# A change to a kernel

A Trainium2 kernel in raw Bass. Each change is traced through the code before it is run; then its result is given, and at the end why.

## The kernel

This version passes the check below. Parts that the changes do not touch are left out, as marked.

~~~python
from contextlib import ExitStack
import numpy as np
import concourse.bass as bass
from concourse import mybir
F32 = mybir.dt.float32
BF16 = mybir.dt.bfloat16
I32 = mybir.dt.int32
ALU = mybir.AluOpType
ACT = mybir.ActivationFunctionType
AX = mybir.AxisListType
P = 128
B, S, D = 64, 128, 128
# ... lines 13 to 16 left out
GT = GB * S
EPS = 1e-5
MASK = (125.0, 61.0 * 2 ** 17, 9.0 * 2 ** 9)
class Count:
    def __init__(self, sem, per):
        self.sem, self.per = sem, per
    def at(self, t, j=0):
        v = t * self.per + j
        return max(v, 0) if isinstance(v, int) else v
class Chain:
    def __init__(self, sem):
        self.sem, self.base, self.n = sem, 0, 0
# ... lines 29 to 33 left out
def looped(eng, sem, turns, per, prologue, body, tail):
# ... lines 35 to 43 left out
    assert chain.n == per, chain.n
# ... lines 45 to 49 left out
def attention(nc, const, banks, tag, x_in, x_out, wq, wk, wv, wo, scale, bq=None, bk=None, bv=None, bo=None,
# ... lines 51 to 70 left out
    elif ln is not None:
# ... lines 72 to 75 left out
    uses = sorted(slot, key=lambda u: slot[u])
    NU = len(uses)
    nu = {u: n for n, u in enumerate(uses)}
# ... lines 79 to 84 left out
    with ExitStack() as st:
        def sb(name, shape, dt=F32):
            return st.enter_context(nc.sbuf_tensor(f"{tag}_{name}", shape, dt))
        def sem(name, per=1):
            return Count(nc.alloc_semaphore(f"{tag}_{name}"), per)
        dram_q = nc.dram_tensor(f"{tag}_q_parts", (2, PARTS, P, GT), BF16, kind="Internal").ap()
        dram_k = nc.dram_tensor(f"{tag}_k_parts", (2, sum(K_TIMES), P, kt), BF16, kind="Internal").ap()
# ... lines 92 to 154 left out
        zeros = half_pow[:, 0:1].unsqueeze(1).to_broadcast([P, H, GT // 2])
# ... lines 156 to 167 left out
        def _(sp):
            def load_w(dst, src):
                sp.dma_start(dst, src).then_inc(s_w.sem, 16)
            def load_weights():
                if ln is not None:
                    for j, t in enumerate(ln):
                        load_w(lnw[:, j, :], t.rearrange("(a d) -> a d", a=1).to_broadcast([P, D]))
                for j, t in enumerate((wq, wk, wv, wo)):
                    load_w(w[:, j, :], t)
                for j, t in enumerate((bq, bk)):
                    if t is not None:
                        load_w(bqk[:, j:j + 1], t.rearrange("(d a) -> d a", a=1))
                if rms:
                    for j, t in enumerate(rms):
                        load_w(bqk[:, j:j + 1], t)
                if bv is not None:
                    load_w(bvb[:], bv.rearrange("(a d) -> a d", a=1).to_broadcast([P, D]))
                if bo is not None:
                    load_w(bob[:], bo.rearrange("(a d) -> a d", a=1).to_broadcast([P, D]))
# ... lines 187 to 199 left out
            def save_parts(g, par):
# ... lines 201 to 206 left out
                for part, times in enumerate(K_TIMES):
                    save(dram_k[par, at:at + times], qp[:, 1, part:part + 1, 0:kt].to_broadcast([P, times, kt]))
                    at += times
            def fill_stack(g, par):
                if isinstance(g, int) and g == 1:
# ... lines 212 to 257 left out
        def _(pe):
# ... lines 259 to 293 left out
            def scores(i, lb, c):
# ... lines 295 to 300 left out
                if mask is not None:
                    o = bankS[c % 2][:, 0:4 * sk].rearrange("p (h k) -> p h k", h=4)
                    for part in range(2):
                        pe.matmul(o, hide[:, part, :], hidden[:, l, q, :].unsqueeze(1).to_broadcast([P, 4, S2]),
# ... lines 305 to 356 left out
            def out(b):
                pe.wait_ge(s_oT.sem, s_oT.at(b + 1))
                pe.wait_ge(s_r.sem, s_r.at(b))
                if gate is None:
                    pe.wait_ge(s_nmT.sem, s_nmT.at(min(b + 4, B) if isinstance(b, int) else b + 4))
# ... lines 362 to 410 left out
        def _(act):
# ... lines 412 to 421 left out
            def prep(u, g, par):
# ... lines 423 to 433 left out
                if u in ("q", "k", "qn", "kn"):
# ... lines 435 to 440 left out
                    elif bias is not None:
# ... lines 442 to 517 left out
        def _(dve):
# ... lines 519 to 540 left out
            def front_scale(v, ch, g, par):
                v.wait_ge(s_xs.sem, s_xs.at(g + 1))
                v.sem_inc(s_xpfree.sem, 1)
                v.tensor_tensor(xn[:], xn[:], lnw[:, 0, :].unsqueeze(1).to_broadcast([P, GB, D]), ALU.mult).then_inc(s_xm.sem, 1)
            def front_shift(v, ch, g, par):
                v.wait_ge(s_xm.sem, s_xm.at(g + 1))
                v.tensor_tensor(xn[:], xn[:], lnw[:, 1, :].unsqueeze(1).to_broadcast([P, GB, D]), ALU.add).then_inc(s_xn.sem, 1)
# ... lines 548 to 560 left out
            def rms_norm(v, ch, g, t):
# ... lines 562 to 564 left out
                v.tensor_tensor(q4, q4, ms[:, 2, t, :].rearrange("p (b h) -> p b h", h=H).unsqueeze(2).to_broadcast([P, GB, DH, H]), ALU.mult).then_inc(s_qn.sem, 1)
# ... lines 566 to 574 left out
            def value_rows(v, ch, g, par):
# ... lines 576 to 578 left out
                if bv is not None:
                    ins = v.tensor_tensor(vS[0:sk, par], src, bvb[0:sk, :].unsqueeze(1).to_broadcast([sk, GB, D]), ALU.add)
# ... lines 581 to 587 left out
            if ln is not None:
                work += list(zip(norm_at, (front_stats, front_norm, front_scale, front_shift)))
# ... lines 590 to 624 left out
            def weighted(v, ch, b, lm):
# ... lines 626 to 632 left out
                v.tensor_tensor(heads(on[:]), o[:, :, 0:DH], rden[:].unsqueeze(2).to_broadcast([P, H, DH]),
# ... lines 634 to 691 left out
            def turn(v, ch, i):
                first, last = isinstance(i, int) and i == 0, isinstance(i, int) and i == TURNS - 1
# ... lines 694 to 708 left out
        def _(pool):
# ... lines 710 to 771 left out
            def gated(b, lm, c, loaded):
# ... lines 773 to 776 left out
                pool.tensor_tensor(ws, ws, gp[:, lm // GB, lm % GB, :].unsqueeze(1).to_broadcast([P, 4, S2]), ALU.mult).then_inc(s_pg.sem, 1)
            def step(i, lb, c, live):
# ... lines 779 to 784 left out
                if c == 1 and lb % GB == 0 and bo is not None and live(1):
# ... lines 786 to 788 left out
                    pool.tensor_tensor(xr[:, l], xr[:, l], bob[:].unsqueeze(1).to_broadcast([P, GB, D]), ALU.add).then_inc(s_xb.sem, 1)
# ... lines 790 to 815 left out
def experts(nc, const, banks, x, x1, y, a):
# ... lines 817 to 828 left out
    with ExitStack() as st:
        def sb(name, shape, dt=F32):
            return st.enter_context(nc.sbuf_tensor(f"moe_{name}", shape, dt))
        def sem(name, per=1):
            return Count(nc.alloc_semaphore(f"moe_{name}"), per)
        rows_in = nc.dram_tensor("moe_rows_in", (SORTED * P, DN), F32, kind="Internal").ap()
        results = nc.dram_tensor("moe_results", (B * S + SORTED * P, D), F32, kind="Internal").ap()
# ... lines 836 to 901 left out
        def _(sp):
# ... lines 903 to 915 left out
            sp.dma_start(gbs[:], gb.rearrange("(a e) -> a e", a=1).to_broadcast([P, E])).then_inc(s_wf.sem, 16)
            for n, t in enumerate((g_, b_)):
# ... lines 918 to 926 left out
            load_w(b2s[:].rearrange("p e d -> p (e d)"), b2.rearrange("e d -> (e d)").rearrange("(a n) -> a n", a=1).to_broadcast([P, E * D]))
# ... lines 928 to 958 left out
        def _(pe):
# ... lines 960 to 1023 left out
            def turn(i, last=False):
                for l in range(2):
                    q = 2 * i + l
                    for j in range(GB):
                        if j + 1 < GB:
                            mids(q, l, j + 1)
                        elif not (last and l):
# ... lines 1031 to 1109 left out
        def _(dve):
# ... lines 1111 to 1129 left out
            def choose():
# ... lines 1131 to 1136 left out
                every = lambda t: t.unsqueeze(1).to_broadcast([P, TILES, E])
                each = lambda t: t.unsqueeze(2).to_broadcast([P, TILES, E])
# ... lines 1139 to 1145 left out
            def route():
# ... lines 1147 to 1156 left out
                count = upto[:, :, TILES - 1:TILES].to_broadcast([P, E, TILES])
                then(dve.tensor_tensor(place[:], count, full[:].unsqueeze(1).to_broadcast([P, E, TILES]), ALU.is_gt))
# ... lines 1159 to 1164 left out
                then(dve.tensor_tensor(place[:], place[:], used[:, 3, :].unsqueeze(2).to_broadcast([P, E, TILES]), ALU.add))
                then(dve.tensor_tensor(each(place[:]), each(place[:]), chosen, ALU.mult))
                then(dve.tensor_reduce(row[:].rearrange("p g b -> p (g b)"), all_experts(place[:]), AX.X, ALU.add))
                then(dve.tensor_tensor(of[:], used[0:1, 1, :].unsqueeze(1).to_broadcast([1, SORTED, E]),
                                       number[0:1, :].unsqueeze(2).to_broadcast([1, SORTED, E]), ALU.is_le))
# ... lines 1170 to 1297 left out
                        pool.indirect_dma_start(rows_in, bass.IndirectOffsetOnAxis(ix[:, l, b:b + 1], 0), hs[:, l, b, :], None).then_inc(s_sc[l].sem, 16)
            with pool.Fori(0, QTURNS) as i:
                for l in range(2):
                    pool.wait_ge(s_to.sem, s_to.at(2 * i + l + 1))
                    pool.sem_inc(s_step, 1)
                    for b in range(GB):
                        pool.wait_ge(s_ye.sem, s_ye.at(GB * (2 * i + l) + b + 1))
                        pool.sem_inc(s_step, 1)
                        pool.indirect_dma_start(results, bass.IndirectOffsetOnAxis(ixo[:, l, b:b + 1], 0), ye[:, l, b, :], None).then_inc(s_sy[l].sem, 16)
            def add(i, k):
                g = LOADS * i + k
                pool.wait_ge(s_co[k].sem, s_co[k].at(i + 1))
                pool.sem_inc(s_step, 1)
                pool.tensor_tensor(flat(xs[:, g]), flat(xs[:, g]), flat(x1s[:, g]), ALU.add).then_inc(s_fin[0].sem, 1)
            def close(i, first=False):
                for k in range(0, LOADS, 2):
                    add(i, k)
                    for l in range(2):
                        if not first or k:
                            powers(s_fvar, s_fpw, s_fpow, LOADS * i + k - 2 + l, l)
            close(0, first=True)
            with pool.Fori(1, NG // LOADS) as i:
                close(i)
            for l in range(2):
                powers(s_fvar, s_fpw, s_fpow, NG - 2 + l, l)
def mamba(nc, const, banks, x, y, a):
    DI, NS, RANK, CK, NC = 256, 16, 8, 4, 2
# ... lines 1325 to 1330 stand in the diff
    FAR = 1e28
    A_MIN = 1e-25
    ident, half_pow = const["ident"], const["half_pow"]
    pre = ("fw_", "bw_")
    def par_(name):
        return a["L0_attn_" + name]
    ORDER = {6: (["xT", "o", "c1", "z1", "dt0", "m0"], ["xT", "c1", "z1", "dt0", "o"]),
             7: (["c0", "z0", "xd", "dt1", "yT", "m1"], ["f", "c0", "z0", "xd", "dt1"])}
    PREP, FF = ("xT", "c0", "c1", "z0", "z1", "xd", "dt0", "dt1"), ("yT", "m0", "m1", "f")
    def happens(g, d, name):
        if name in PREP:
            return 2 * g + d < 2 * NG - 1
        return g >= 1 or (name == "o" and d == 1)
    place = {}
    for k in (6, 7):
        n = 0
        for name in ORDER[k][1]:
            if name in PREP:
                place[-1, 1, name] = (k, n)
                n += 1
        for g in range(NG + 1):
            for d in range(2):
                for name in ORDER[k][d]:
                    if happens(g, d, name) and not (g == NG and d == 1 and name == "o"):
                        place[g, d, name] = (k, n)
                        n += 1
    def use(g, d, name):
        if isinstance(g, int):
# ... lines 1359 to 1361 left out
    def use_first(name):
        return place[-1, 1, name]
    PE_AT = ({0: ["xT"], 2: ["o:0"], 3: ["c0:0", "c0:1"], 5: ["c0:2"], 7: ["o:1", "c0:3"], 8: ["o:2"], 10: ["z0"], 11:
              ["c1:0", "c1:1", "c1:2", "c1:3"], 14: ["z1", "xd:0", "xd:1"], 17: ["dt0"], 18: ["dt1"], 22: ["yT:0"],
              23: ["yT:1"], 27: ["m0"], 28: ["m1"]},
             {0: ["xT", "f:0"], 1: ["f:1"], 3: ["c1:0", "c0:0"], 4: ["c1:1", "c1:2"], 6: ["c0:1"], 7: ["c1:3"], 8:
              ["c0:2"], 9: ["c0:3"], 12: ["z0"], 14: ["z1", "xd:0", "xd:1"], 17: ["dt0"], 18: ["dt1"], 21: ["o:0"],
              22: ["o:1", "o:2"]})
    ACT_AT = ({2: ["xT"], 10: ["c0"], 11: ["o"], 12: ["z0"], 14: ["o_norm", "c1"], 16: ["z1"], 17: ["xd"], 20: ["dt0"],
               21: ["dt1"], 22: ["exp"], 23: ["one"], 25: ["log"], 27: ["yT"], 28: ["move"], 30: ["m0"], 31: ["m1"]},
              {2: ["xT"], 4: ["f"], 9: ["f_norm"], 11: ["c1"], 12: ["c0"], 14: ["z0"], 15: ["f_out"], 16: ["z1"], 17: ["xd"],
               19: ["dt0"], 20: ["dt1"], 21: ["exp"], 22: ["one"], 24: ["o"], 25: ["log"], 27: ["move"], 30: ["o_norm"]})
    DVE_AT = ({1: ["y"], 11: ["o_stats"], 14: ["z0", "u"], 15: ["z0_read"], 17: ["z1"], 18: ["z1_read"], 23: ["e"], 26:
               ["rest"], 29: ["lo"], 30: ["dtu"]},
              {2: ["y"], 5: ["f_stats"], 10: ["f_affine"], 13: ["u", "z0"], 14: ["z0_read"], 15: ["z1"], 16: ["z1_read"],
               21: ["rest"], 22: ["e"], 26: ["o_stats"], 29: ["lo"], 30: ["dtu"]})
    POOL_AT = ({5: ["gated"], 15: ["o_pow"], 31: ["dt", "far"]},
               {8: ["f_pow"], 13: ["out_pow"], 14: ["gated"], 26: ["dt"], 30: ["o_pow"], 31: ["far"]})
    LAST = ("y", "gated", "o", "o_stats", "o_pow", "o_norm")
    def side(at, g, d, k):
        for what in at[d].get(k, []):
            name = what.split(":")[0]
            kind = name if name in PREP else ("o" if name in LAST else ("f" if name[0] == "f" and name != "far" else name))
            if kind in ("u", "z0_read", "z1_read", "move", "exp", "one", "log", "rest", "lo", "e", "dtu", "dt", "far"):
                kind = "xT"
            if kind == "out_pow":
# ... lines 1388 to 1399 stand in the diff
        wck = sb("wck", [P, 2, CK, DI])
        cb = sb("cb", [P, 2, NC])
        wx = sb("wx", [P, 2, NC, XM])
        wdt = sb("wdt", [RANK, 2, DI])
        bdt = sb("bdt", [P, 2, NC])
        A = sb("A", [P, 2, NC, NS])
        Dp = sb("Dp", [P, 2, NC])
        wo = sb("wo", [P, 2, NC, D])
        nw = sb("nw", [P, 3])
        fin = sb("fin", [P, 2, D])
        w1 = sb("w1", [P, DI])
        b1 = sb("b1", [P, NC])
        w2 = sb("w2", [P, NC, D])
        yTb = sb("yTb", [P, GT])
        xg = sb("xg", [P, 2, GB, D])
        xTp = sb("xTp", [P, GB, PADS + S])
        cc = sb("cc", [P, NC, GT])
        tu = sb("tu", [P, NC, GT])
        tz = sb("tz", [P, NC, GT])
        one = sb("one", [P, 1])
        u = sb("u", [P, 2, NC, GT])
        sz = sb("sz", [P, 2, NC, GT])
        xd = sb("xd", [XM, GT])
        ch_hi = sb("C_hi", [CROW + NS, GT], BF16)
# ... lines 1424 to 1430 stand in the diff
        yd = sb("yd", [P, NC, GT])
        nrm = sb("nrm", [P, 2, GB, D])
        yT = sb("yT", [P, GT])
        md = sb("md", [P, NC, GT])
        ff = sb("ff", [P, GB, D])
        xo = sb("xo", [P, 2, GB, D])
        ost = sb("ost", [P, 3, GB, 8])
        ovar = sb("ovar", [P, 3, 4, GB])
        s_w = sem("weights"); s_set = sem("setup"); s_A = sem("rates"); s_x = sem("x_loaded", 16)
        s_store = [sem(f"stored{l}", 16) for l in range(2)]
        s_pb = {k: sem(f"side{k}_written") for k in (6, 7)}
        s_pf = {k: sem(f"side{k}_read") for k in (6, 7)}
# ... lines 1443 to 1453 stand in the diff
        s_nrm = sem("normed"); s_yT = sem("sum_turned"); s_md = sem("relu", 2); s_ff = sem("ff_normed"); s_xr = [sem(f"residual_loaded{l}", 16) for l in range(2)]; s_o = sem("out")
        s_dve = nc.alloc_semaphore("m_dve_done"); s_pool = nc.alloc_semaphore("m_pool_setup")
        s_act = nc.alloc_semaphore("m_act_setup"); s_step = nc.alloc_semaphore("m_passed")
        NW = 2 * 12 + 6
        x_g, o_g = [t.rearrange("(g b) t d -> g t b d", b=GB) for t in (x, y)]
        turned_by = (ident, flip)
        convw = Bb[:, 0, 0:4, :].rearrange("p a t -> p (a t)")
        block = st.enter_context(nc.Block())
        def schedule(turn):
            def run(eng):
                turn(0, first=True)
                with eng.Fori(1, TURNS - 1) as i:
                    turn(i)
                turn(TURNS - 1, last=True)
            return run
        @block.sync
        def _(sp):
            def load_w(dst, src):
                sp.dma_start(dst, src).then_inc(s_w.sem, 16)
            def row(t, n):
                return t.rearrange("(a d) -> a d", a=1).to_broadcast([n, t.shape[0]])
            sp.dma_start(xg[:, 0], x_g[0]).then_inc(s_x.sem, 16)
            for d in range(2):
                W = lambda n: par_(pre[d] + n)
                load_w(win[:, d, :], W("Win"))
                load_w(convw[:, d * CK * DI:(d + 1) * CK * DI], row(W("convw").rearrange("c k -> (c k)"), P))
                load_w(cb[:, d, :], W("convb"))
                for lo, n, at in ((0, RANK, 0), (RANK, NS, BROW), (RANK + NS, NS, CROW)):
                    sp.wait_ge(s_set.sem, s_set.at(1))
                    load_w(wx[:, d, :, at:at + n], W("Wx").rearrange("(c p) j -> p c j", p=P)[:, :, lo:lo + n])
                load_w(wdt[:, d, :], W("Wdt"))
                load_w(bdt[:, d, :], W("bdt"))
                load_w(A[:, d], W("Alog").rearrange("(c p) s -> p c s", p=P))
                load_w(Dp[:, d, :], W("D"))
                load_w(wo[:, d], W("Wout").rearrange("(c p) j -> p c j", p=P))
                load_w(nw[:, d:d + 1], par_(("fwn_w", "fwn_b")[d]).rearrange("(p a) -> p a", a=1))
            for n, t in enumerate(("fin_w", "fin_b")):
                load_w(fin[:, n, :], row(par_(t), P))
            load_w(w1[:], par_("ff_W1"))
            load_w(b1[:], par_("ff_b1"))
            load_w(w2[:], par_("ff_W2").rearrange("(c p) j -> p c j", p=P))
            load_w(nw[:, 2:3], par_("ff_b2").rearrange("(p a) -> p a", a=1))
            def spread_B(n, g, d):
# ... lines 1497 to 1506 stand in the diff
                sp.dma_start(o_g[g], xo[:, l]).then_inc(s_store[l].sem, 16)
            def load(g, l):
                sp.wait_ge(s_nrm.sem, s_nrm.at(2 * g - 2))
                sp.sem_inc(s_step, 1)
                sp.dma_start(xg[:, l], x_g[g]).then_inc(s_x.sem, 16)
            def residual(g, l, turn):
                sp.wait_ge(s_store[l].sem, s_store[l].at(turn))
                sp.sem_inc(s_step, 1)
                sp.dma_start(xo[:, l], x_g[g]).then_inc(s_xr[l].sem, 16)
            def turn(i, first=False, last=False):
                for l in range(2):
                    g = 2 * i + l
                    spread_B(2 * g + 1, g, 1)
                    if not (first and not l):
                        residual(g - 1, 1 - l, i if l else i - 1)
                    if not (last and l):
                        load(g + 1, 1 - l)
                    if not (first and not l):
                        store(g - 1, 1 - l)
                    if not (last and l):
                        spread_B(2 * g + 2, g + 1, 0)
            sp.wait_ge(s_A.sem, s_A.at(2))
            spread_B(0, 0, 0)
            schedule(turn)(sp)
            residual(NG - 1, 1, TURNS - 1)
            store(NG - 1, 1)
# ... lines 1533 to 1535 left out
        def _(pe):
# ... lines 1537 to 1539 left out
            def piece(at, what, n, g, l, d):
# ... lines 1541 to 1561 left out
                if name == "xd":
                    pe.wait_ge(s_u.sem, s_u.at(n + 1))
                    ins = pe.matmul(o[0:XM, :], wx[:, d, part, :], u[:, d, part, :], start=(part == 0), stop=(part == NC - 1))
                    end = part == NC - 1
                if name in ("dt0", "dt1"):
                    pe.wait_ge(s_xd.sem, s_xd.at(n + 1))
                    ins = pe.matmul(o, wdt[:, d, c * P:(c + 1) * P], xd[0:RANK, :], start=True, stop=True)
                if name == "o":
                    if part == 0:
                        ins = pe.matmul(o, turned_by[d][:], xg[:, l].rearrange("p b d -> p (b d)"), start=True, stop=False)
                    else:
                        pe.wait_ge(s_yz.sem, s_yz.at(n + 1))
                        for b in (2 * part - 2, 2 * part - 1):
                            for c in range(NC):
                                ins = pe.matmul(o[:, b * D:(b + 1) * D], yd[:, c, b * S:(b + 1) * S], wo[:, d, c, :], start=False,
                                                stop=(b == GB - 1 and c == NC - 1))
                    end = part == 2
                if name == "yT":
                    if part == 0:
                        pe.wait_ge(s_nrm.sem, s_nrm.at(2 * g + 2))
                        pe.sem_inc(s_step, 1)
                    for b in (2 * part, 2 * part + 1):
                        pe.matmul(o[:, b * S:(b + 1) * S], nrm[:, 0, b, :], ident[:], start=True, stop=False)
                        ins = pe.matmul(o[:, b * S:(b + 1) * S], nrm[:, 1, b, :], flip[:], start=False, stop=True)
                    end = part == 1
                if name in ("m0", "m1"):
                    pe.wait_ge(s_yT.sem, s_yT.at(g + 1))
                    ins = pe.matmul(o, w1[:, c * P:(c + 1) * P], yT[:], start=True, stop=True)
                if name == "f":
                    if part == 0:
                        pe.wait_ge(s_md.sem, s_md.at(g + 1))
                    for b in (2 * part, 2 * part + 1):
                        for c in range(NC):
                            pe.matmul(o[:, b * D:(b + 1) * D], md[:, c, b * S:(b + 1) * S], w2[:, c, :], start=(c == 0), stop=False)
                        ins = pe.matmul(o[:, b * D:(b + 1) * D], yTb[:, b * S:(b + 1) * S], ident[:], start=False, stop=True)
                    end = part == 1
                if end:
                    ins.then_inc(s_pb[k].sem, 1)
            def spread_C(n, d, s):
# ... lines 1601 to 1613 stand in the diff
                    return (2 * g + 1, g, l, 1) if d == 0 else (2 * g + 2, g + 1, 1 - l, 0)
                if what == "o":
                    return (2 * g - 1, g - 1, 1 - l, 1) if d == 0 else (2 * g, g, l, 0)
                return (None, g - 1, 1 - l, None)
            def unit(g, l, d):
                n = 2 * g + d
                begins = not (isinstance(g, int) and n == 0)
# ... lines 1621 to 1631 stand in the diff
            def turn(i, first=False, last=False):
                for l in range(2):
                    for d in range(2):
                        unit(2 * i + l, l, d)
            for what in ("xT", "c1:0", "c1:1", "c1:2", "c1:3", "c0:0", "c0:1", "c0:2", "c0:3", "z0", "z1", "xd:0", "xd:1", "dt0", "dt1"):
                piece(use_first, what, 0, 0, 0, 0)
            schedule(turn)(pe)
            for k in range(SL - LAG, SL):
                add(2 * NG - 1, k)
            for d, names in ((0, ("o:0", "o:1", "o:2", "yT:0", "yT:1", "m0", "m1")), (1, ("f:0", "f:1"))):
                for what in names:
                    piece(lambda name: use(NG, d, name), what, *of(what.split(":")[0], NG, 0, d))
        @block.scalar
        def _(act):
            act.wait_ge(s_w.sem, 16 * NW)
            act.wait_ge(s_set.sem, 2)
            act.activation(A[:], A[:], ACT.Exp).then_inc(s_act, 1)
            act.activation(cb[:], cb[:], ACT.Copy, scale=0.5).then_inc(s_act, 1)
            act.activation(wo[:], wo[:], ACT.Copy, scale=0.5).then_inc(s_act, 1)
            act.activation(nw[:, 1:2], nw[:, 1:2], ACT.Copy, scale=2.0).then_inc(s_act, 1)
            act.wait_ge(s_act, 4)
            act.activation(nw[:, 2:3], nw[:, 2:3], ACT.Identity, bias=nw[:, 1:2]).then_inc(s_act, 1)
            act.wait_ge(s_act, 5)
            act.sem_inc(s_A.sem, 1)
            act.wait_ge(s_A.sem, s_A.at(2))
            def flat(t):
                return t.rearrange("p c t -> p (c t)")
            def prep(at, n, d, what):
# ... lines 1660 to 1677 left out
                if what == "xd":
                    o, free = src("xd")
                    act.wait_ge(s_Bd.sem, s_Bd.at(n))
                    act.wait_ge(s_Cs.sem, s_Cs.at(n))
                    act.wait_ge(s_C.sem, s_C.at(n - 1))
                    act.activation(xd[:], o[0:XM, :], ACT.Copy)
                    act.activation(ch_hi[CROW:, :], o[CROW:CROW + NS, :], ACT.Copy).then_inc(s_hi.sem, 1)
                    act.activation(Cs[0:NS, d, :], o[CROW:CROW + NS, :], ACT.Copy).then_inc(free, 1)
                    act.wait_ge(s_pf[7].sem, s_pf[7].at(at("xd")[1] + 1))
                    act.sem_inc(s_xd.sem, 1)
                if what == "move":
                    act.wait_ge(s_rest.sem, s_rest.at(n + 1))
                    act.activation(ch_mid[CROW:, :], ch_r[CROW:, :], ACT.Copy).then_inc(s_mid.sem, 1)
                    act.activation(Cs[32:32 + NS, d, :], ch_r[CROW:, :], ACT.Copy).then_inc(s_Csh.sem, 1)
# ... lines 1692 to 1719 left out
            def forward(at, g, l, what):
# ... lines 1721 to 1733 left out
                elif what == "f":
# ... lines 1735 to 1741 left out
            def decay(n, d, k):
                s, c = k // NC, k % NC
                if k == 0:
                    act.wait_ge(s_dt.sem, s_dt.at(n + 1))
                act.wait_ge(s_h.sem, s_h.at(n, k - 1))
                act.activation(banks[k % 2], dt[:, d, c, :], ACT.Exp, scale=A[:, d, c, s:s + 1]).then_inc(s_dA.sem, 1)
            def work(at, what, g, l, d):
                if what == "o":
                    output(at, g if d else g - 1, 1 - d)
                elif what == "o_norm":
                    normed(nrm[:, 1 - d], nrm[:, 1 - d], 0, 2 * g + d - 1).then_inc(s_nrm.sem, 1)
                elif what in FF or what[:2] == "f_":
# ... lines 1754 to 1756 left out
            def unit(g, l, d):
                for k in range(SL):
                    decay(2 * g + d, d, k)
# ... lines 1760 to 1765 left out
            for what in ("xT", "c1", "c0", "z0", "z1", "xd", "move", "dt0", "dt1", "exp", "one", "log"):
# ... lines 1767 to 1772 left out
        def _(dve):
            def prep(v, ch, at, n, d, what):
                if what == "u":
# ... lines 1776 to 1778 left out
                    v.wait_ge(s_yd.sem, s_yd.at(n - 1))
                    v.scalar_tensor_tensor(u[:, d], tu[:], 1.0, cc[:], ALU.add, ALU.mult).then_inc(s_u.sem, 1)
                if what in ("z0", "z1"):
# ... lines 1782 to 1784 left out
                    v.wait_ge(s_yz.sem, s_yz.at(n - 1))
# ... lines 1786 to 1791 left out
                if what == "rest":
# ... lines 1793 to 1795 left out
                    c = slice(CROW, CROW + NS)
                    v.tensor_tensor(ch_r[c, :], xd[c, :], ch_hi[c, :], ALU.subtract).then_inc(s_rest.sem, 1)
                if what == "lo":
                    v.wait_ge(s_mid.sem, s_mid.at(n + 1))
                    v.wait_ge(s_C.sem, s_C.at(n - 1))
                    c = slice(CROW, CROW + NS)
                    v.tensor_tensor(Cs[c, d, :], ch_r[c, :], ch_mid[c, :], ALU.subtract).then_inc(s_Cs.sem, 1)
# ... lines 1803 to 1805 left out
                if what == "dtu":
                    v.wait_ge(s_dr.sem, s_dr.at(n + 1))
                    v.wait_ge(s_dB.sem, s_dB.at(n - 1))
                    v.tensor_tensor(dtu[:, d], dt[:, d], u[:, d], ALU.mult).then_inc(s_dtu.sem, 1)
            def post(v, ch, at, n, g, d, what):
                if what == "y":
                    v.wait_ge(s_yz.sem, s_yz.at(n))
                    for c in range(NC):
                        v.wait_ge(s_ya.sem, s_ya.at(n, SL - 1 + c))
                        v.scalar_tensor_tensor(yd[:, c, :], u[:, d, c, :], Dp[:, d, c:c + 1], banks[4 + c], ALU.mult, ALU.add).then_inc(s_yd.sem, 1)
# ... lines 1816 to 1824 left out
                v.wait_ge(ch.sem, ch.next())
                v.sem_inc(s_step, 1)
                for b in range(GB):
                    ins = v.bn_aggr(ost[:, j, b, 6:8], ost[:, j, b, 0:6])
                ins.then_inc(ch.sem, 1)
                v.wait_ge(ch.sem, ch.next())
                v.wait_ge(s_pow[j].sem, s_pow[j].at(n))
                v.tensor_scalar(ovar[:, j, 2, :], ost[:, j, :, 6], -1.0, None, ALU.mult)
                v.tensor_scalar(ovar[:, j, 0, :], ost[:, j, :, 7], EPS, None, ALU.add).then_inc(s_var[j].sem, 1)
            def forward(v, ch, at, g, l, what, turn):
                if what == "f_stats":
                    k, m = at("f")
                    v.wait_ge(s_pf[k].sem, s_pf[k].at(m + 1))
                    stats(v, ch, 1, lambda b: ff[:, b, :], g)
                if what == "f_affine":
                    v.wait_ge(s_ff.sem, s_ff.at(g + 1))
                    v.wait_ge(s_xr[l].sem, s_xr[l].at(turn + 1))
                    for other, op in ((fin[:, 0, :].unsqueeze(1).to_broadcast([P, GB, D]), ALU.mult),
                                      (fin[:, 1, :].unsqueeze(1).to_broadcast([P, GB, D]), ALU.add), (xo[:, l], ALU.add)):
                        v.tensor_tensor(ff[:], ff[:], other, op).then_inc(ch.sem, 1)
                        v.wait_ge(ch.sem, ch.next())
                    stats(v, ch, 2, lambda b: ff[:, b, :], g)
            def scan(v, n, d, k):
                v.wait_ge(s_dA.sem, s_dA.at(n, k + 1))
                v.wait_ge(s_dB.sem, s_dB.at(n, k + 1))
                v.tensor_tensor_scan(h[:, k % RING, :], banks[k % 2], h[:, k % RING, :], 0.0, ALU.mult, ALU.add).then_inc(s_h.sem, 1)
# ... lines 1851 to 1858 stand in the diff
                v.tensor_scalar(A[:], A[:], A_MIN, -1.0, ALU.max, ALU.mult).then_inc(ch.sem, 1)
                v.wait_ge(ch.sem, ch.next())
                for d in range(2):
                    taps = convw[:, d * CK * DI:(d + 1) * CK * DI].rearrange("p (c k) -> p k c", k=CK)
                    for k in range(CK):
                        ins = v.tensor_tensor(wck[:, d, k, :], win[:, d, 0:DI], taps[:, k, :], ALU.mult)
                ins.then_inc(ch.sem, 1)
                v.wait_ge(ch.sem, ch.next())
                v.sem_inc(s_A.sem, 1)
                for what in ("u", "z0", "z0_read", "z1", "z1_read", "rest", "lo", "e", "dtu"):
                    prep(v, ch, use_first, 0, 0, what)
            def work(v, ch, at, what, i, g, l, d):
                if what in LAST:
                    post(v, ch, at, 2 * g + d - 1, g if d else g - 1, 1 - d, what)
                elif what[:2] == "f_":
                    forward(v, ch, at, g - 1, 1 - l, what, i if l else i - 1)
                else:
                    prep(v, ch, at, 2 * g + d + 1, 1 - d, what)
            def unit(v, ch, i, g, l, d):
# ... lines 1878 to 1886 stand in the diff
            def turn(v, ch, i):
                for l in range(2):
                    for d in range(2):
                        unit(v, ch, i, 2 * i + l, l, d)
            def tail(v, ch):
                times_C(v, 2 * NG - 1, SL - 1)
                for d, names in ((0, ("y", "o_stats")), (1, ("f_stats", "f_affine"))):
                    for what in names:
                        work(v, ch, lambda name: use(NG, d, name), what, TURNS, NG, 0, d)
            of_unit, of_group = 2, 2 + 3 + 2
            looped(dve, s_dve, TURNS, 4 * of_unit + 2 * of_group, prologue, turn, tail)
        @block.gpsimd
        def _(pool):
            m = 0
            def then(ins):
                nonlocal m
                m += 1
                ins.then_inc(s_pool, 1)
                pool.wait_ge(s_pool, m)
            then(pool.memset(wx[:], 0.0))
            pool.sem_inc(s_set.sem, 1)
            then(pool.memset(one[:], 1.0))
            then(pool.memset(flip[:], 0.0))
            then(pool.affine_select(out=flip[:], in_=flip[:], compare_op=ALU.not_equal, fill=1.0, base=-(P - 1),
                                    pattern=[[1, P]], channel_multiplier=1))
            then(pool.memset(selC[:], 0.0))
            for part in range(3):
                then(pool.affine_select(out=selC[:], in_=selC[:], compare_op=ALU.not_equal, fill=1.0, base=-32 * part,
                                        pattern=[[-1, NS], [0, P]], channel_multiplier=1))
            then(pool.memset(xTp[:, :, 0:PADS], 0.0))
            then(pool.memset(Cs[:], 0.0))
            pool.sem_inc(s_set.sem, 1)
            def prep(n, d, what):
                if what == "dt":
                    pool.wait_ge(s_ln.sem, s_ln.at(n + 1))
                    pool.wait_ge(s_dA.sem, s_dA.at(n - 1))
                    pool.tensor_tensor(tu[:], tu[:], cc[:], ALU.subtract).then_inc(s_d1.sem, 1)
                    pool.wait_ge(s_d1.sem, s_d1.at(n + 1))
                    pool.tensor_tensor(dt[:, d], tu[:], tz[:], ALU.add).then_inc(s_dr.sem, 1)
                if what == "far":
                    pool.wait_ge(s_dtu.sem, s_dtu.at(n + 1))
                    pool.sem_inc(s_step, 1)
                    pool.memset(dt[:, d].rearrange("p c (b t) -> p (c b) t", t=S)[:, :, 0:1], FAR).then_inc(s_dt.sem, 1)
            def gated(n, d):
                pool.wait_ge(s_yd.sem, s_yd.at(n + 1))
                pool.tensor_tensor(yd[:], yd[:], sz[:, d], ALU.mult).then_inc(s_yz.sem, 1)
            def power(j, n):
                pool.wait_ge(s_var[j].sem, s_var[j].at(n + 1))
                pool.tensor_tensor(ovar[:, j, 1, :], ovar[:, j, 0, :], half_pow[:, 0:GB], ALU.pow).then_inc(s_pw[j].sem, 1)
                pool.wait_ge(s_pw[j].sem, s_pw[j].at(n + 1))
                pool.tensor_tensor(ovar[:, j, 3, :], ovar[:, j, 1, :], ovar[:, j, 2, :], ALU.mult).then_inc(s_pow[j].sem, 1)
            def inputs(n, g, d, k):
                s, c = k // NC, k % NC
# ... lines 1940 to 1947 stand in the diff
                    gated(n - 1, 1 - d)
                elif what == "o_pow":
                    power(0, n - 1)
                elif what == "f_pow":
                    power(1, g - 1)
                elif what == "out_pow":
                    power(2, g - 1)
                else:
                    prep(n + 1, 1 - d, what)
# ... lines 1957 to 1962 stand in the diff
                for l in range(2):
                    for d in range(2):
                        unit(2 * i + l, d)
            for what in ("dt", "far"):
                prep(0, 0, what)
            schedule(turn)(pool)
            for d, names in ((0, ("gated", "o_pow")), (1, ("f_pow", "out_pow"))):
                for what in names:
                    work(what, NG, d)
def quantized(nc, const, banks, x, y, a):
    I = 352
    IC = 3
    IL = I - 2 * P
    QMAX = 127.0
    MAGIC = float(1.5 * 2 ** 23)
    TURNS = NG // 2
    LC = 4
    ident, identb, ones_row, half_pow = const["ident"], const["identb"], const["ones_row"], const["half_pow"]
    with ExitStack() as st:
        def sb(name, shape, dt=F32):
            return st.enter_context(nc.sbuf_tensor(f"q_{name}", shape, dt))
        def sem(name, per=1):
            return Count(nc.alloc_semaphore(f"q_{name}"), per)
        xs = sb("x", [P, B, D])
        wgu = sb("wgu", [P, 2 * IC, D])
        wd = sb("wd", [P, I])
# ... lines 1989 to 2025 left out
        s_gu = sem("gate_up", IC); s_th = sem("tanh", IC); s_h = sem("h", IC)
# ... lines 2027 to 2041 left out
        def _(sp):
            def load_w(dst, src):
                sp.dma_start(dst, src).then_inc(s_w.sem, 16)
            for n, w in enumerate((a["L1_ffn_w_gate"], a["L1_ffn_w_up"])):
# ... lines 2046 to 2048 left out
            for n, t in enumerate((a["L1_ffn_clip_x"], a["L1_ffn_clip_down"])):
                load_w(clip[:, n:n + 1], t.rearrange("(a d) -> a d", a=1).to_broadcast([P, 1]))
# ... lines 2051 to 2058 left out
        def _(pe):
# ... lines 2060 to 2083 left out
            def gate_up(g, par):
                pe.wait_ge(s_xT.sem, s_xT.at(g + 1))
                for c in range(IC):
                    pe.wait_ge(s_h.sem, s_h.at(g - 1, c + 1))
# ... lines 2088 to 2118 left out
        def _(act):
# ... lines 2120 to 2135 left out
            def tanh(g):
                for c in range(IC):
                    act.wait_ge(s_gu.sem, s_gu.at(g, c + 1))
                    act.wait_ge(s_h.sem, s_h.at(g - 1, c + 1))
# ... lines 2140 to 2176 left out
        def _(dve):
# ... lines 2178 to 2227 left out
            def largest(v, g):
                v.wait_ge(s_h.sem, s_h.at(g + 1))
                v.tensor_reduce(hmax[:, bass.ds(g, 1)] if not isinstance(g, int) else hmax[:, g:g + 1],
                                hg[:, g, :, :], AX.XY, ALU.max, apply_absolute_value=True).then_inc(s_hm.sem, 1)
            def turn(v, ch, i):
                for l in range(2):
                    g = 2 * i + l
                    ready = [None] * IC
                    def times_gate(c):
                        v.wait_ge(s_th.sem, s_th.at(g, c + 1))
                        v.wait_ge(s_h.sem, s_h.at(g - 1, c + 1))
                        v.scalar_tensor_tensor(t1[:, c, :], th[:, c, :], 1.0, banks[2 + 2 * c], ALU.add, ALU.mult).then_inc(ch.sem, 1)
                        ready[c] = ch.next()
                    def times_up(c):
                        v.wait_ge(ch.sem, ready[c])
                        v.scalar_tensor_tensor(hg[:, g, c, :], t1[:, c, :], kk[:, c:c + 1], banks[3 + 2 * c], ALU.mult, ALU.mult).then_inc(s_h.sem, 1)
                    times_gate(0)
                    if not (isinstance(g, int) and g == 0):
# ... lines 2246 to 2266 left out
            def turn2(v, ch, i):
                last = isinstance(i, int) and i == TURNS - 1
                for l in range(2):
# ... lines 2270 to 2274 left out
                    v.tensor_tensor(r[:, l].rearrange("p (b d) -> p b d", b=GB), banks[2 + l].rearrange("p (b d) -> p b d", b=GB),
                                    dsc[:].unsqueeze(1).to_broadcast([P, GB, D]), ALU.mult).then_inc(s_yr.sem, 1)
                    if not (isinstance(g, int) and g == 0):
# ... lines 2278 to 2307 left out
            def add(g, l):
                pool.wait_ge(s_yr.sem, s_yr.at(g + 1))
                pool.sem_inc(s_step, 1)
                pool.tensor_tensor(xg[:, g, :], xg[:, g, :], r[:, l], ALU.add).then_inc(s_add.sem, 1)
# ... lines 2312 to 2355 left out
def build(nc, a, out, stages="MXFNYQ"):
# ... lines 2357 to 2377 left out
    with ExitStack() as st:
        banks = [st.enter_context(nc.psum_tensor(f"bank{n}", [P, 512], F32))[:] for n in range(8)]
        const = constants(nc, st, banks)
        x = a["x"]
        for n, stage in enumerate(stages):
            y = out if n == len(stages) - 1 else nc.dram_tensor(f"x_stage{n}", (B, S, D), F32, kind="Internal").ap()
            if stage == "F":
                x1 = nc.dram_tensor("x_ffn", (B, S, D), F32, kind="Internal").ap()
# ... lines 2386 to 2400 left out
def kernel(**inputs):
# ... lines 2402 to 2405 left out
    for name, value in inputs.items():
# ... lines 2407 to 2419 left out
        a[name] = nc.dram_tensor("in_" + name, v.shape, mybir.dt.from_np(v.dtype), kind="ExternalInput").ap()
    out = nc.dram_tensor("out_x", (B, S, D), F32, kind="ExternalOutput").ap()
    build(nc, a, out)
    return run_bass_kernel_spmd(nc, [arrays], core_ids=[0]).results[0]["out_x"]
~~~

## The check

Each version is built for the chip and then run in the instruction-level simulator with its race detector on. The run must end, and the outputs must be finite and agree with the reference within bounds. A version can fail by a data race, a semaphore race, a deadlock, NaN or inf, wrong values, a read of memory that it has not written, or a refusal by the build. The simulator fills memory that was never written with NaN and refuses most reads of bytes that still belong to an earlier tile.

## Change 1, to the kernel above

~~~diff
--- before.py
+++ after.py
@@ -1325,6 +1325,10 @@
     SL = NS * NC
     RING = 8
     LAG = 2
+    ON_POOL = (5, 11)
+    ON_DVE = tuple(n for n in range(NS) if n not in ON_POOL)
+    BEHIND = 4
+    DSL, PSL = NC * len(ON_DVE), NC * len(ON_POOL)
     TURNS = NG // 2
     PADS = CK - 1
     BROW, CROW, XM = 32, 64, 96
@@ -1388,12 +1392,25 @@
                 kind = "f"
             if not isinstance(g, int) or happens(g, d, kind):
                 yield what
+    def added_at(j):
+        late, k = j - LAG - BEHIND, j - LAG
+        return [n for n in (late,) if 0 <= n < SL and n // NC in ON_POOL] + [n for n in (k,) if 0 <= n < SL and n // NC in ON_DVE]
+    added = [k for j in range(SL + LAG) for k in added_at(j)]
+    assert sorted(added) == list(range(SL)) and added[-NC:] == [SL - 2, SL - 1]
+    def summed(n, k):
+        return (n, added.index(k) + 1) if k >= 0 else (n - 1, added.index(SL + k) + 1)
+    def times(n, k):
+        c = k % NC
+        return n, NC * ON_DVE.index(k // NC) + c + 1
+    def times_pool(n, k):
+        c = k % NC
+        return n, NC * ON_POOL.index(k // NC) + c + 1
     with ExitStack() as st:
         def sb(name, shape, dt=F32):
             return st.enter_context(nc.sbuf_tensor(f"m_{name}", shape, dt))
         def sem(name, per=1):
             return Count(nc.alloc_semaphore(f"m_{name}"), per)
-        Bd = nc.dram_tensor("m_B", (2, NS, GT), F32, kind="Internal").ap()
+        Bd = nc.dram_tensor("m_B", (2, NS + len(ON_POOL), GT), F32, kind="Internal").ap()
         flip = sb("flip", [P, P])
         selC = sb("selC", [CROW + NS, NS, P], BF16)
         win = sb("win", [P, 2, 2 * DI])
@@ -1424,7 +1441,7 @@
         ch_r = sb("C_rest", [CROW + NS, GT])
         ch_mid = sb("C_mid", [CROW + NS, GT], BF16)
         Cs = sb("Cs", [CROW + NS, 2, GT], BF16)
-        Bb = sb("Bb", [P, 2, NS, GT])
+        Bb = sb("Bb", [P, 2, NS + len(ON_POOL), GT])
         dt = sb("dt", [P, 2, NC, GT])
         dtu = sb("dtu", [P, 2, NC, GT])
         h = sb("h", [P, RING, GT])
@@ -1443,11 +1460,11 @@
         s_u = sem("u"); s_tz = [sem(f"tanh_gate{c}") for c in range(NC)]; s_sz = sem("gate", 2); s_xd = sem("xd")
         s_cc = sem("conv", 2)
         s_hi = sem("C_hi"); s_rest = sem("C_rest"); s_mid = sem("C_mid"); s_Cs = sem("C_lo"); s_Csh = sem("C_moved")
-        s_Bd = sem("B_stored", 16); s_Bb = [sem(f"B_spread{d}", 16) for d in range(2)]
+        s_Bd = sem("B_stored", 16 * (1 + len(ON_POOL))); s_Bb = [sem(f"B_spread{d}", 16) for d in range(2)]
         s_ab = sem("abs", 4); s_z = sem("exp_abs"); s_w1 = sem("one_plus"); s_ln = sem("log"); s_e = sem("correction")
         s_d1 = sem("log_corrected"); s_dr = sem("dt_raw"); s_dtu = sem("dtu"); s_dt = sem("dt")
-        s_C = sem("C_spread", NS); s_dA = sem("decay", SL); s_dB = sem("input", SL); s_h = sem("state", SL)
-        s_hC = sem("state_C", SL); s_ya = sem("summed", SL); s_yd = sem("y_D", 2); s_yz = sem("y_gated")
+        s_C = sem("C_spread", len(ON_DVE)); s_dA = sem("decay", SL); s_dB = sem("input", SL); s_h = sem("state", SL)
+        s_hC = sem("state_C", DSL); s_hP = sem("state_C_by_pool", PSL); s_ya = sem("summed", SL); s_yd = sem("y_D", 2); s_yz = sem("y_gated")
         s_var = [sem(f"var{n}") for n in range(3)]
         s_pw = [sem(f"pow{n}") for n in range(3)]
         s_pow = [sem(f"norm_scales{n}") for n in range(3)]
@@ -1497,10 +1514,12 @@
                 sp.wait_ge(s_xd.sem, s_xd.at(n + 1))
                 sp.sem_inc(s_step, 1)
                 sp.wait_ge(s_dB.sem, s_dB.at(n - 1))
-                sp.dma_start(Bd[d], xd[BROW:BROW + NS, :]).then_inc(s_Bd.sem, 16)
+                sp.dma_start(Bd[d, 0:NS], xd[BROW:BROW + NS, :]).then_inc(s_Bd.sem, 16)
+                for j, s in enumerate(ON_POOL):
+                    sp.dma_start(Bd[d, NS + j:NS + j + 1], xd[CROW + s:CROW + s + 1, :]).then_inc(s_Bd.sem, 16)
                 sp.wait_ge(s_Bd.sem, s_Bd.at(n + 1))
                 sp.dma_start(Bb[:, d].rearrange("p s t -> p (s t)"),
-                             Bd[d].rearrange("s t -> (s t)").rearrange("(a n) -> a n", a=1).to_broadcast([P, NS * GT])).then_inc(s_Bb[d].sem, 16)
+                             Bd[d].rearrange("s t -> (s t)").rearrange("(a n) -> a n", a=1).to_broadcast([P, (NS + len(ON_POOL)) * GT])).then_inc(s_Bb[d].sem, 16)
             def store(g, l):
                 sp.wait_ge(s_o.sem, s_o.at(g + 1))
                 sp.sem_inc(s_step, 1)
@@ -1601,13 +1620,17 @@
                 if s == 0:
                     pe.wait_ge(s_Cs.sem, s_Cs.at(n + 1))
                     pe.wait_ge(s_Csh.sem, s_Csh.at(n + 1))
-                pe.wait_ge(s_hC.sem, s_hC.at(n, 2 * s - 2))
-                pe.matmul(banks[2 + s % 2], selC[:, s, :], Cs[:, d, :], start=True, stop=True).then_inc(s_C.sem, 1)
+                at = ON_DVE.index(s)
+                pe.wait_ge(s_hC.sem, s_hC.at(n, NC * (at - 1)))
+                pe.matmul(banks[2 + at % 2], selC[:, s, :], Cs[:, d, :], start=True, stop=True).then_inc(s_C.sem, 1)
             def add(n, k):
                 s, c = k // NC, k % NC
                 if s == 0:
                     pe.wait_ge(s_yd.sem, s_yd.at(n - 1, c + 1))
-                pe.wait_ge(s_hC.sem, s_hC.at(n, k + 1))
+                if s in ON_POOL:
+                    pe.wait_ge(s_hP.sem, s_hP.at(*times_pool(n, k)))
+                else:
+                    pe.wait_ge(s_hC.sem, s_hC.at(*times(n, k)))
                 pe.matmul(banks[4 + c], ident[:], h[:, k % RING, :], start=(s == 0), stop=(s == NS - 1)).then_inc(s_ya.sem, 1)
             def of(what, g, l, d):
                 if what in PREP:
@@ -1621,11 +1644,11 @@
                 for k in range(SL):
                     if k == 0:
                         spread_C(n, d, 0)
-                    if k >= LAG:
-                        add(n, k - LAG)
-                    elif begins:
+                    for state in added_at(k):
+                        add(n, state)
+                    if k < LAG and begins:
                         add(n - 1, SL - LAG + k)
-                    if k % 2 == 1 and k // 2 + 1 < NS:
+                    if k % 2 == 1 and k // 2 + 1 in ON_DVE:
                         spread_C(n, d, k // 2 + 1)
                     for what in side(PE_AT, g, d, k):
                         piece(lambda name: use(g, d, name), what, *of(what.split(":")[0], g, l, d))
@@ -1851,8 +1874,9 @@
             def times_C(v, n, k):
                 s = k // NC
                 v.wait_ge(s_h.sem, s_h.at(n, k + 1))
-                v.wait_ge(s_C.sem, s_C.at(n, s + 1))
-                v.tensor_tensor(h[:, k % RING, :], h[:, k % RING, :], banks[2 + s % 2], ALU.mult).then_inc(s_hC.sem, 1)
+                at = ON_DVE.index(s)
+                v.wait_ge(s_C.sem, s_C.at(n, at + 1))
+                v.tensor_tensor(h[:, k % RING, :], h[:, k % RING, :], banks[2 + at % 2], ALU.mult).then_inc(s_hC.sem, 1)
             def prologue(v, ch):
                 v.wait_ge(s_w.sem, 16 * NW)
                 v.wait_ge(s_act, 4)
@@ -1878,9 +1902,9 @@
                 n = 2 * g + d
                 for k in range(SL):
                     scan(v, n, d, k)
-                    if k:
+                    if k and (k - 1) // NC in ON_DVE:
                         times_C(v, n, k - 1)
-                    elif not (isinstance(g, int) and n == 0):
+                    elif not k and not (isinstance(g, int) and n == 0):
                         times_C(v, n - 1, SL - 1)
                     for what in side(DVE_AT, g, d, k):
                         work(v, ch, lambda name: use(g, d, name), what, i, g, l, d)
@@ -1940,8 +1964,12 @@
                 if k == 0:
                     pool.wait_ge(s_Bb[d].sem, s_Bb[d].at(g + 1))
                     pool.sem_inc(s_step, 1)
-                pool.wait_ge(s_ya.sem, s_ya.at(n, k + 1 - RING))
+                pool.wait_ge(s_ya.sem, s_ya.at(*summed(n, k - RING)))
                 pool.tensor_tensor(h[:, k % RING, :], dtu[:, d, c, :], Bb[:, d, s, :], ALU.mult).then_inc(s_dB.sem, 1)
+            def times_C(n, d, k):
+                s = k // NC
+                pool.wait_ge(s_h.sem, s_h.at(n, k + 1))
+                pool.tensor_tensor(h[:, k % RING, :], h[:, k % RING, :], Bb[:, d, NS + ON_POOL.index(s), :], ALU.mult).then_inc(s_hP.sem, 1)
             def work(what, g, d):
                 n = 2 * g + d
                 if what == "gated":
@@ -1957,6 +1985,8 @@
             def unit(g, d):
                 for k in range(SL):
                     inputs(2 * g + d, g, d, k)
+                    if k >= BEHIND and (k - BEHIND) // NC in ON_POOL:
+                        times_C(2 * g + d, d, k - BEHIND)
                     for what in side(POOL_AT, g, d, k):
                         work(what, g, d)
             def turn(i, first=False, last=False):
~~~

### Trace

1. Hunks in order.
- Constants: ON_POOL=(5,11), ON_DVE holds the other 14 states, BEHIND=4, DSL=28, PSL=4.
- Helpers `added_at`, `added`, `summed`, `times`, `times_pool`; Bd grows from 16 to 18 rows.
- Bb grows to `[P, 2, 18, GT]`.
- Per-turn counts: s_Bd 48, s_C 14, s_hC 28; new s_hP with 4.
- `spread_B`: two more DMAs (C rows from xd into Bd rows 16 and 17), broadcast of 18 rows.
- PE: `spread_C` alternates banks 2/3 by position in ON_DVE; `add` picks s_hC or s_hP; `unit` adds in a new order.
- DVE: `times_C` uses `at`; `unit` skips k=10, 11, 22, 23.
- Pool: `inputs` waits through `summed`; new `times_C`, run four steps late.

2. The add order, by hand. SL=32, LAG=2. j=2..11 adds 0..9. j=12 and 13 give nothing (late is 6, 7; k is 10, 11). j=14 adds 12, j=15 adds 13, j=16 adds 10 and 14, j=17 adds 11 and 15, j=18..23 adds 16..21. j=24 and 25 give nothing, j=26 adds 24, j=27 adds 25, j=28 adds 22 and 26, j=29 adds 23 and 27, then 28, 29, and 30, 31 at j=32, 33. All 32 appear and the last two are 30, 31, so both asserts hold. In PE `unit`, k=0 and 1 yield nothing from `added_at`, and `add(n - 1, SL - LAG + k)` supplies 30 and 31. The tail adds the same two for the last unit.

3. Does the accumulation survive the reordering? In bank 4+c the first add is s=0 (`start`) and the last is s=15 (`stop`); states 5 and 11 fall inside. Nothing else opens a group in banks 4 and 5. `y` waits `s_ya.at(n, SL - 1 + c)`: count 31 is add 30, count 32 is add 31. Only the order of fp32 sums moves.

4. Ring slot reuse. Is slot k%8 free when `inputs` writes it? k=18 follows state 10: index 12, wait 13, which includes the PE read of 10. k=19 follows 11: index 14, wait 15. k=20 follows 12: wait 11. k=22 follows 14: wait 14. k=30 follows 22: wait 25; k=31 follows 23: index 26, wait 27. In the next unit k=2 follows 26: (n-1)*32+26, and 26 has index 25. k=7 follows 31: 32. For n=0 the negative value is clamped by `max(v, 0)`. Matmuls complete in order per the Trainium skill's TensorE page, so each count covers its read.

5. State 10 end to end. Pool `inputs(10)` increments s_dB; DVE scan waits dB 11 and increments s_h; Pool at step 14 waits `s_h.at(n, k + 1)`=11, multiplies in place, and increments s_hP to 1; PE add waits `times_pool`=(n, 1). State 11 gives 2, 22 gives 3, 23 gives 4; Pool issues them in that order. DVE does not touch the slot in between, since `(k - 1) // NC in ON_DVE` is false at k=11, 12, 23, 24. At k=0 the `elif not k` branch still multiplies state 31 of the previous unit.

6. Counts on DVE: states 0..9 give 1..10, 12 gives `times`=2*5+0+1=11, 31 gives 28. These match the real increments.

7. Banks 2 and 3. s=6 is at=5, bank 3, waits hC 8, so at 0..3 are finished; the prior user of bank 3 is at=3. s=12 is at=10, bank 2, waits 18, so at 0..8 are finished. At unit start at=0 waits n*28-2, which is at=12 of the previous unit finished, the last user of bank 2; at=13 remains in bank 3. DVE waits s_C at+1 and PE spreads 14 per unit at k=0 and odd k except 9 and 21. No bank is overwritten while read.

8. Bd and Bb. The source row `xd[CROW + s:CROW + s + 1]` is partition 69 or 75, below XM=96, written by `act.activation(xd[:], ...)` before s_xd rises. Destination rows 16 and 17 match `NS + ON_POOL.index(s)`. Three DMAs share s_Bd; could a partial count release the broadcast? The wait is the full 48(n+1), and none of the next unit's stores is issued before it. ACT's `s_Bd.at(n)` likewise covers all three reads before xd is rewritten. Both rearranges and `(NS + len(ON_POOL)) * GT`=9216 agree. `convw` is still the first 2048 contiguous elements of Bb.

9. Is Bb rewritten under the new Pool read? `spread_B` waits `s_dB.at(n - 1)`, which needs `inputs(31)` of unit n-2. That one waits s_ya 27, add 23, which waited s_hP 4. So both late multiplies are proven finished by semaphores, not by queue order alone.

10. Waiting cycles near step 14. Pool 14 and 15 need scans 10 and 11. In the d=1 unit scan 11 stands behind `f_affine`, which needs ACT f_norm and Pool f_pow at step 8, earlier. In d=0 ACT `o_norm` at 14 needs Pool o_pow at 15, behind `times_C(11)`, which only needs scan 11. Then c1, u, z0_read (DVE 15) and PE `xd` at 14 follow. Pool 18 needs PE step 16's add 10; Pool 19 needs add 14 (DVE step 15) and add 11. All these are earlier steps.

11. Waiting cycles near the end. In d=0 DVE at step 30 holds at `dtu` for Pool `dt`, which stands behind `inputs(31)`. That needs add 26 (DVE step 27) and add 23 (Pool step 27), with PE m0 and m1 at 27 and 28 needing ACT yT at 27. ACT 27 needs scan 25. Pool 30 needs count 25, the first add of PE step 28. DVE has already passed step 27, so no ring closes. In d=1 Pool dt at 26 needs ACT log at 25, which needs no scan later than 23.

12. Space. The m_ tensors come to 198,584 bytes per partition with Bb at 73,728. Against about 208 KiB usable that leaves about 14,200 for the constants, whose shapes are left out; the named ones look small. The operands of the new multiply are all SBUF, legal for Pool. One more semaphore is allocated; the total over all stages cannot be formed from the printed lines.

13. Values: the fp32 C row replaces the sum of three bf16 parts for two states, at least as exact. The scans start at 0.0 and are untouched.

14. Weighing up: no fault was found. The riskiest access is Pool's in-place multiply four steps late, with the slot reused at k+8; it is closed by `s_ya.at(*summed(n, k - RING))` together with `s_hP.at(*times_pool(n, k))`. What remains is the unseen constant and semaphore totals. The forecast is a pass.

Verdict before the run: it passes the check (chance of passing: 90 in 100).

### Result

The version passed the check.

## Why change 1 passed

A near version failed with a data race:

~~~text
PsumBankConflict: PSUM bank conflict (core 0): PE WRITE(bank2) and the earlier DVE READ(bank2) both use PSUM bank 2, partitions 0-31, and nothing orders them: the earlier instruction is DVE instruction #84 and engine PE is only synchronized with DVE instructions through #81.
Prior Instruction I-4913 : DVE TensorTensor wait:S[m_C_spread]>=15 out=[dt.float32@m_h_set+3072:[[4096, 128], [1, 512]]] in=[dt.float32@m_h_set+3072:[[4096, 128], [1, 512]], dt.float32@bank2_set:[[512, 128], [1, 512]]] op=AluOpType.mult  update:S[m_state_C]++1
[cut]
~~~

From that version to this one:

~~~diff
--- before.py
+++ after.py
@@ -1326,5 +1326,5 @@
     RING = 8
     LAG = 2
-    ON_POOL = (5,)
+    ON_POOL = (5, 11)
     ON_DVE = tuple(n for n in range(NS) if n not in ON_POOL)
     BEHIND = 4
~~~

The easiest place to break was the handover of banks 2 and 3 between units. `spread_C` for `at` 0 writes bank 2 and waits `s_hC.at(n, NC * (at - 1))`, the previous units' multiplies less the last 2. With `ON_POOL = (5, 11)`, 14 states stay on DVE. The last, `at` 13, reads bank 3, and `at` 12, the last reader of bank 2, is covered by that wait. The next write to bank 3 waits for the full count.

The near version had `ON_POOL = (5,)`, so 15 states. Its last one, `at` 14, reads bank 2. PE waited for 28 of 30 multiplies and then wrote bank 2. The message names that DVE read: `m_C_spread` at 15, and h offset 3072, which is slot 6, state 30. It increments `m_state_C` to 29, one past the wait.

The rule comes from the message and the Trainium skill's PSUM page: two engines on one bank and quadrant must be ordered. That the number of DVE states must be even follows from the code. The kernel before the change had 16 states, also even. On trn2 the near version would risk a collision or overwritten C values (not run).

The trace in hindsight. Step 7 decided it: it found `at` 12 finished and only `at` 13 left, in bank 3, which is the point where the near version breaks. One phrase there is false: "odd k except 9 and 21". k=31 is skipped too, since 31 // 2 + 1 is 16, which is not in `ON_DVE`; its count of 14 spreads is right. Step 14 ranks the ring slots as riskiest; those waits hold as recounted. Step 12 rested on left-out constants and semaphore totals, and the pass settles that both fit the build. Steps 10 and 11 leaned partly on left-out waits, and the pass settles that no ring closes in the simulator.

To carry over. When states are removed from a two-bank rotation whose wait trails by one state, check the wrap to the next unit: the last state's bank must differ from the first's, or the first write must wait for the full count.
